# Packing of the upper triangle moved from GpSimd to ScalarE in two-row pieces, with the last store's packing shared with VectorE

A Trainium2 kernel in raw Bass, reviewed for correctness before it was run.

## The reference

~~~python
import numpy as np
import jax
import jax.numpy as jnp
def _softmax(x, axis=-1):
    return jax.nn.softmax(x, axis=axis)
def _gelu(x):
    return jax.nn.gelu(x, approximate=True)
def _silu(x):
    return jax.nn.silu(x)
def _sigmoid(x):
    return jax.nn.sigmoid(x)
def _layernorm(x, axis=-1, eps=1e-05):
    m = jnp.mean(x, axis=axis, keepdims=True)
    v = jnp.var(x, axis=axis, keepdims=True)
    return (x - m) / jnp.sqrt(v + eps)
def _scatter_add(tgt, idx, src, axis=0):
    return tgt.at[idx].add(src)
def _segment_sum(src, seg, n):
    return jax.ops.segment_sum(src, seg, n)
kernel_name = 'mk_rec_standalone_d1_rec_r8_6679c5'
def setup_inputs(seed: int=0):
    np.random.seed(seed)
    _w = jnp.asarray
    def _rec_inputs():
        import jax
        import jax.numpy as jnp
        _rk = jax.random.key(seed)
        r_x = 0.00021031 + 1.00007 * jax.random.normal(jax.random.fold_in(_rk, 1), (2048, 64, 128), jnp.float32)
        return r_x
    r_x = _rec_inputs()
    def _L0_rec_setup():
        import jax, jax.numpy as jnp
        import numpy as np
        NUM_FEATURES = 64
        _IU, _JU = np.triu_indices(NUM_FEATURES, k=1)
        key = jax.random.key(seed)
        x = jax.random.normal(key, (512, NUM_FEATURES, 128), dtype=jnp.float32)
        return {'x': x}
    _L0_rec_all = _L0_rec_setup()
    _L0_rec_in = {k: v for k, v in _L0_rec_all.items() if k in ()}
    del _L0_rec_all
    return {'r_x': r_x}
def reference(r_x):
    import jax
    import jax.numpy as jnp
    def _L0_rec_ref(x):
        import jax, jax.numpy as jnp
        import numpy as np
        NUM_FEATURES = 64
        _IU, _JU = np.triu_indices(NUM_FEATURES, k=1)
        gram = jnp.einsum('bfd,bgd->bfg', x, x)
        return gram[:, _IU, _JU]
    y = _L0_rec_ref(r_x)
    return y
_drawn_inputs = setup_inputs
def setup_inputs(seed=0):
    import zlib
    import numpy as np
    out = dict(_drawn_inputs(seed))
    spreads = {}
    factors = {}
    for name, (base, spread) in spreads.items():
        noise = np.random.default_rng([zlib.crc32(name.encode()), seed]).standard_normal(out[name].shape)
        drawn = base * np.exp(spread * noise) if base else spread * noise
        out[name] = jnp.asarray(drawn.astype(out[name].dtype))
    for name, factor in factors.items():
        out[name] = (out[name] * factor).astype(out[name].dtype)
    return out
~~~

## The kernel before

This version passed the check below.

~~~python
def build(nc, x, out):
    import concourse.mybir as mybir
    from contextlib import ExitStack
    fp32 = mybir.dt.float32
    ALU = mybir.AluOpType
    P = 128
    BLK = 32
    B, F, D = x.shape
    NOUT = out.shape[1]
    FPP = 8
    UB = P * FPP // F
    PAIRS = UB // 2
    UNITS = B // UB
    GU = BLK // PAIRS
    SG = 4
    PARTS = 2
    SU = SG * GU
    STORES = UNITS // SU
    HF = F // 2
    TH = FPP // 2
    XS, TS, XTS, QS = 8, 4, 8, 2
    BODY = QS * SU
    TURNS = UNITS // BODY
    assert BODY % XS == BODY % XTS == 0 and UNITS == TURNS * BODY
    BG = BODY // GU
    BT = BG * (GU - 1)
    BS = BODY // SU
    NT = GU - 1
    AHEAD = (2, 8, 8, 8, 8)
    assert AHEAD[-1] - AHEAD[0] == 2 * NT
    N0 = sum(F - 1 - i for i in range(HF))
    N1 = NOUT - N0
    NBLK = (P // BLK) ** 2
    x_units = x.rearrange("(u b) (g t) d -> u (b g) (t d)", b=UB, t=FPP)
    out_stores = out.rearrange("(s g b h) n -> s h b g n", g=SG, b=BLK, h=2)
    with ExitStack() as ctx:
        def sb(name, shape):
            return ctx.enter_context(nc.sbuf_tensor(name, shape, fp32))
        def sem(name):
            return ctx.enter_context(nc.semaphore(name))
        x_sb = sb("x_sb", [P, XS, FPP * D])
        xt_sb = sb("xt_sb", [P, XTS, UB * F])
        square = sb("square", [P, QS, SG, HF * F])
        upper = sb("upper", [P, QS, SG, N0])
        lower = sb("lower", [P, QS, SG, N1])
        ident = sb("ident", [P, P])
        xt_ps = ctx.enter_context(nc.psum_tensor("xt_ps", [P, TS, TH, P], fp32))
        gram_ps = ctx.enter_context(nc.psum_tensor("gram_ps", [P, BLK, F], fp32))
        ident_zeroed = sem("ident_zeroed")
        ident_ready = sem("ident_ready")
        loaded = [sem(f"loaded{s}") for s in range(XS)]
        transposed = sem("transposed")
        moved = sem("moved")
        blocked = sem("blocked")
        grams = sem("grams")
        swapped = sem("swapped")
        waited = sem("waited")
        packed = sem("packed")
        stored = [sem(f"stored{s}") for s in range(QS)]
        block = ctx.enter_context(nc.Block())
        def known(turn):
            return isinstance(turn, int)
        def turns(eng, body):
            body(0)
            with eng.Fori(1, TURNS) as turn:
                body(turn)
        @block.gpsimd
        def _(pool):
            nc.gpsimd.memset(ident[:, :], 0.0).then_inc(ident_zeroed, 1)
            pool.wait_ge(ident_zeroed, 1)
            nc.gpsimd.affine_select(out=ident[:, :], in_=ident[:, :], compare_op=ALU.not_equal, fill=1.0,
                                    base=0, pattern=[[-1, P]], channel_multiplier=1).then_inc(ident_ready, 1)
            def pool_wait(semaphore, value):
                pool.wait_ge(semaphore, value)
                pool.sem_inc(waited, 1)
            def pack(turn, s, g0, g1):
                pool_wait(swapped, (turn * BS + s) * SG + g1)
                if not (known(turn) and turn == 0):
                    pool_wait(stored[s], turn * 64)
                for rows, j0, count in ((upper, 0, HF), (lower, HF, HF - 1)):
                    at = 0
                    for i in range(count):
                        n = F - 1 - j0 - i
                        start = i * F + j0 + i + 1
                        last = nc.gpsimd.tensor_copy(rows[:, s, g0:g1, at:at + n], square[:, s, g0:g1, start:start + n])
                        at += n
                last.then_inc(packed, 1)
            def body(turn):
                for s in range(BS):
                    pack(turn, s, 0, SG)
            body(0)
            with pool.Fori(1, TURNS - 1) as turn:
                body(turn)
            pack(TURNS - 1, 0, 0, SG)
            for p in range(PARTS):
                pack(TURNS - 1, BS - 1, p * SG // PARTS, (p + 1) * SG // PARTS)
        @block.sync
        def _(sp):
            def body(turn):
                for k in range(BODY):
                    if not (known(turn) and k < XS):
                        g, u = (k - XS) // GU, k % GU
                        if u < NT:
                            sp.wait_ge(transposed, 2 * (turn * BT + g * NT + u + 1))
                        else:
                            sp.wait_ge(blocked, (turn * BG + g + 1) * NBLK)
                    sp.dma_start(x_sb[:, k % XS, :], x_units[turn * BODY + k]).then_inc(loaded[k % XS], 16)
            turns(sp, body)
        @block.tensor
        def _(pe):
            def transpose_half(turn, k2):
                k, half = k2 // 2 // NT * GU + k2 // 2 % NT, k2 % 2
                if half == 0:
                    pe.wait_ge(loaded[k % XS], 16 * (turn * (BODY // XS) + k // XS + 1))
                if not (known(turn) and turn * 2 * BT + k2 < TS):
                    pe.wait_ge(moved, turn * 2 * BT + k2 - TS + 1)
                for t in range(TH):
                    c = (half * TH + t) * D
                    last = nc.tensor.transpose(xt_ps[:, k2 % TS, t, :], x_sb[:, k % XS, c:c + D], ident[:, :])
                last.then_inc(transposed, 1)
            def gram_unit(turn, k):
                g, u = k // GU, k % GU
                if u < NT:
                    pe.wait_ge(moved, 2 * (turn * BT + g * NT + u + 1))
                else:
                    pe.wait_ge(blocked, (turn * BG + g + 1) * NBLK)
                if k % GU == 0 and not (known(turn) and turn * BODY + k == 0):
                    pe.wait_ge(swapped, turn * BG + k // GU)
                for m in range(PAIRS):
                    for h in range(2):
                        xb = xt_sb[:, k % XTS, (2 * m + h) * F:(2 * m + h + 1) * F]
                        last = nc.tensor.matmul(gram_ps[h * F:(h + 1) * F, k % GU * PAIRS + m, :], xb, xb,
                                                start=True, stop=True)
                last.then_inc(grams, 1)
            def group(turn, g, final=False):
                for u in range(GU):
                    for ahead in range(AHEAD[u], AHEAD[u + 1]):
                        k2 = 2 * g * NT + ahead
                        if k2 < 2 * BT:
                            transpose_half(turn, k2)
                        elif not final:
                            transpose_half(turn + 1, k2 - 2 * BT)
                    gram_unit(turn, g * GU + u)
            pe.wait_ge(ident_ready, 1)
            for k2 in range(AHEAD[0]):
                transpose_half(0, k2)
            for g in range(BG):
                group(0, g)
            with pe.Fori(1, TURNS - 1) as turn:
                for g in range(BG):
                    group(turn, g)
            for g in range(BG):
                group(TURNS - 1, g, final=True)
        @block.scalar
        def _(act):
            def move_half(turn, k, half):
                act.wait_ge(transposed, 2 * (turn * BT + k // GU * NT + k % GU) + half + 1)
                k2 = 2 * (k // GU * NT + k % GU) + half
                if half == 0 and not (known(turn) and turn * BODY + k < XTS):
                    act.wait_ge(grams, turn * BODY + k - XTS + 1)
                nc.scalar.copy(xt_sb[:, k % XTS, :].rearrange("d (c t) -> d t c", t=FPP)[:, half * TH:(half + 1) * TH, :],
                               xt_ps[:, k2 % TS, :, :]).then_inc(moved, 1)
            def store(turn, s, g0, g1):
                for h in range(2):
                    for p0, rows, cols in ((0, upper, slice(0, N0)), (HF, lower, slice(N0, NOUT))):
                        p0 += h * F
                        act.dma_start(out_stores[turn * BS + s, h, :, g0:g1, cols],
                                      rows[p0:p0 + BLK, s, g0:g1, :]).then_inc(stored[s], 16)
            def body(turn):
                for k in range(BODY):
                    if k % GU < NT:
                        for half in range(2):
                            move_half(turn, k, half)
                    if k % SU == SU // 2 and not (known(turn) and turn == 0):
                        act.wait_ge(packed, ((turn - 1) * BS + k // SU + 1))
                        store(turn - 1, k // SU, 0, SG)
            turns(act, body)
            act.wait_ge(packed, STORES - 1)
            store(TURNS - 1, BS - 2, 0, SG)
            for p in range(PARTS):
                act.wait_ge(packed, STORES + p)
                store(TURNS - 1, BS - 1, p * SG // PARTS, (p + 1) * SG // PARTS)
            for s in range(QS):
                act.wait_ge(stored[s], 64 * (TURNS + (s == BS - 1) * (PARTS - 1)))
        @block.vector
        def _(dve):
            def swap_group(turn, g):
                dve.wait_ge(grams, (turn * BG + g + 1) * GU)
                s, a = g // SG, g % SG
                if a == 0 and not (known(turn) and turn == 0):
                    dve.wait_ge(packed, (turn * BS + s - QS + 1))
                nc.vector.transpose(square[:, s, a, :].rearrange("p (i j) -> p j i", j=F),
                                    gram_ps.rearrange("p b j -> p j b")).then_inc(swapped, 1)
            def block_unit(turn, g):
                k = g * GU + GU - 1
                dve.wait_ge(loaded[k % XS], 16 * (turn * (BODY // XS) + k // XS + 1))
                if not (known(turn) and turn * BODY + k < XTS):
                    dve.wait_ge(grams, turn * BODY + k - XTS + 1)
                for r in range(P // BLK):
                    for c in range(P // BLK):
                        src = x_sb[r * BLK:(r + 1) * BLK, k % XS, :].rearrange("b (t d) -> b t d", t=FPP)
                        dst = xt_sb[c * BLK:(c + 1) * BLK, k % XTS, r * BLK * FPP:(r + 1) * BLK * FPP]
                        nc.vector.transpose(dst.rearrange("d (b t) -> d t b", t=FPP),
                                            src[:, :, c * BLK:(c + 1) * BLK]).then_inc(blocked, 1)
            def body(turn):
                for g in range(BG):
                    swap_group(turn, g)
                    if g + 1 < BG:
                        block_unit(turn, g + 1)
                    else:
                        block_unit(turn + 1, 0)
            block_unit(0, 0)
            body(0)
            with dve.Fori(1, TURNS - 1) as turn:
                body(turn)
            for g in range(BG):
                swap_group(TURNS - 1, g)
                if g + 1 < BG:
                    block_unit(TURNS - 1, g + 1)
_IN = "r_x"
def kernel(**inputs):
    import numpy as np
    import concourse.bacc as bacc
    from concourse import mybir
    from concourse.bass_utils import run_bass_kernel_spmd
    a = np.ascontiguousarray(inputs[_IN])
    batches, features, _ = a.shape
    nc = bacc.Bacc("TRN2", target_bir_lowering=False, num_devices=1)
    x = nc.dram_tensor("x", a.shape, mybir.dt.float32, kind="ExternalInput").ap()
    out = nc.dram_tensor("out", (batches, features * (features - 1) // 2), mybir.dt.float32,
                         kind="ExternalOutput").ap()
    build(nc, x, out)
    r = run_bass_kernel_spmd(nc, [{"x": a}], core_ids=[0])
    return r.results[0]["out"]
~~~

## The change

The change takes the triangle packing off GpSimd. ScalarE now does it, in 33 pieces per store, most of which copy two adjacent rows with one access pattern, and a quarter of the pieces follows each group's PSUM moves. A two-row piece writes one element too many, and the next piece of the same half overwrites it. For the last store, ScalarE packs the first two groups and VectorE packs the other two, so that the tail is shorter.

~~~diff
--- before.py
+++ after.py
@@ -12,9 +12,9 @@
     PAIRS = UB // 2
     UNITS = B // UB
     GU = BLK // PAIRS
     SG = 4
-    PARTS = 2
+    LAST = SG // 2
     SU = SG * GU
     STORES = UNITS // SU
     HF = F // 2
     TH = FPP // 2
@@ -29,8 +29,11 @@
     AHEAD = (2, 8, 8, 8, 8)
     assert AHEAD[-1] - AHEAD[0] == 2 * NT
     N0 = sum(F - 1 - i for i in range(HF))
     N1 = NOUT - N0
+    PIECES = [(half, i, 2) for i in range(0, HF - 2, 2) for half in (0, 1)]
+    PIECES += [(0, HF - 2, 1), (1, HF - 2, 1), (0, HF - 1, 1)]
+    NP = len(PIECES)
     NBLK = (P // BLK) ** 2
     x_units = x.rearrange("(u b) (g t) d -> u (b g) (t d)", b=UB, t=FPP)
     out_stores = out.rearrange("(s g b h) n -> s h b g n", g=SG, b=BLK, h=2)
     with ExitStack() as ctx:
@@ -53,48 +56,43 @@
         moved = sem("moved")
         blocked = sem("blocked")
         grams = sem("grams")
         swapped = sem("swapped")
-        waited = sem("waited")
         packed = sem("packed")
+        packed_last = sem("packed_last")
         stored = [sem(f"stored{s}") for s in range(QS)]
         block = ctx.enter_context(nc.Block())
         def known(turn):
             return isinstance(turn, int)
         def turns(eng, body):
             body(0)
             with eng.Fori(1, TURNS) as turn:
                 body(turn)
+        def pack(eng, copy, done, before, s, g0, g1, lo, hi):
+            for piece in range(lo, hi):
+                half, i, count = PIECES[piece]
+                rows, j0 = ((upper, 0), (lower, HF))[half]
+                if before is not None:
+                    eng.wait_ge(done, before + piece - 1)
+                elif piece >= 2:
+                    eng.wait_ge(done, piece - 1)
+                n = F - 1 - j0 - i
+                at = sum(F - 1 - j0 - r for r in range(i))
+                start = i * F + j0 + i + 1
+                if count == 1:
+                    src = square[:, s, g0:g1, start:start + n]
+                    dst = rows[:, s, g0:g1, at:at + n]
+                else:
+                    src = square[:, s, g0:g1, start:start + 2 * (F + 1)].rearrange(
+                        "p a (r j) -> p a r j", r=2)[:, :, :, 0:n]
+                    dst = rows[:, s, g0:g1, at:at + 2 * n].rearrange("p a (r j) -> p a r j", r=2)
+                copy(dst, src).then_inc(done, 1)
         @block.gpsimd
         def _(pool):
             nc.gpsimd.memset(ident[:, :], 0.0).then_inc(ident_zeroed, 1)
             pool.wait_ge(ident_zeroed, 1)
             nc.gpsimd.affine_select(out=ident[:, :], in_=ident[:, :], compare_op=ALU.not_equal, fill=1.0,
                                     base=0, pattern=[[-1, P]], channel_multiplier=1).then_inc(ident_ready, 1)
-            def pool_wait(semaphore, value):
-                pool.wait_ge(semaphore, value)
-                pool.sem_inc(waited, 1)
-            def pack(turn, s, g0, g1):
-                pool_wait(swapped, (turn * BS + s) * SG + g1)
-                if not (known(turn) and turn == 0):
-                    pool_wait(stored[s], turn * 64)
-                for rows, j0, count in ((upper, 0, HF), (lower, HF, HF - 1)):
-                    at = 0
-                    for i in range(count):
-                        n = F - 1 - j0 - i
-                        start = i * F + j0 + i + 1
-                        last = nc.gpsimd.tensor_copy(rows[:, s, g0:g1, at:at + n], square[:, s, g0:g1, start:start + n])
-                        at += n
-                last.then_inc(packed, 1)
-            def body(turn):
-                for s in range(BS):
-                    pack(turn, s, 0, SG)
-            body(0)
-            with pool.Fori(1, TURNS - 1) as turn:
-                body(turn)
-            pack(TURNS - 1, 0, 0, SG)
-            for p in range(PARTS):
-                pack(TURNS - 1, BS - 1, p * SG // PARTS, (p + 1) * SG // PARTS)
         @block.sync
         def _(sp):
             def body(turn):
                 for k in range(BODY):
@@ -159,37 +157,55 @@
                 if half == 0 and not (known(turn) and turn * BODY + k < XTS):
                     act.wait_ge(grams, turn * BODY + k - XTS + 1)
                 nc.scalar.copy(xt_sb[:, k % XTS, :].rearrange("d (c t) -> d t c", t=FPP)[:, half * TH:(half + 1) * TH, :],
                                xt_ps[:, k2 % TS, :, :]).then_inc(moved, 1)
-            def store(turn, s, g0, g1):
+            def pack_part(turn, s, part):
+                if part == 0:
+                    act.wait_ge(swapped, (turn * BS + s + 1) * SG)
+                    if not (known(turn) and turn == 0):
+                        act.wait_ge(stored[s], turn * 64)
+                before = None if known(turn) and turn == 0 and s == 0 else (turn * BS + s) * NP
+                pack(act, nc.scalar.copy, packed, before, s, 0, SG, part * NP // SG, (part + 1) * NP // SG)
+            def store_half(turn, s, g0, g1, half):
+                p0, rows, cols = ((0, upper, slice(0, N0)), (HF, lower, slice(N0, NOUT)))[half]
                 for h in range(2):
-                    for p0, rows, cols in ((0, upper, slice(0, N0)), (HF, lower, slice(N0, NOUT))):
-                        p0 += h * F
-                        act.dma_start(out_stores[turn * BS + s, h, :, g0:g1, cols],
-                                      rows[p0:p0 + BLK, s, g0:g1, :]).then_inc(stored[s], 16)
+                    q0 = h * F + p0
+                    act.dma_start(out_stores[turn * BS + s, h, :, g0:g1, cols],
+                                  rows[q0:q0 + BLK, s, g0:g1, :]).then_inc(stored[s], 16)
+            def store(turn, s, g0, g1, pieces):
+                act.wait_ge(packed, pieces)
+                for half in range(2):
+                    store_half(turn, s, g0, g1, half)
             def body(turn):
-                for k in range(BODY):
-                    if k % GU < NT:
+                for g in range(BG):
+                    for u in range(NT):
                         for half in range(2):
-                            move_half(turn, k, half)
-                    if k % SU == SU // 2 and not (known(turn) and turn == 0):
-                        act.wait_ge(packed, ((turn - 1) * BS + k // SU + 1))
-                        store(turn - 1, k // SU, 0, SG)
+                            move_half(turn, g * GU + u, half)
+                    s, part = g // SG, g % SG
+                    if part == 0 and not (known(turn) and turn == 0):
+                        store(turn - 1, s, 0, SG, (turn * BS + s - 1) * NP)
+                    if s > 0:
+                        pack_part(turn, s - 1, part)
+                    elif not (known(turn) and turn == 0):
+                        pack_part(turn - 1, BS - 1, part)
             turns(act, body)
-            act.wait_ge(packed, STORES - 1)
-            store(TURNS - 1, BS - 2, 0, SG)
-            for p in range(PARTS):
-                act.wait_ge(packed, STORES + p)
-                store(TURNS - 1, BS - 1, p * SG // PARTS, (p + 1) * SG // PARTS)
+            t, s = TURNS - 1, BS - 1
+            store(t, s - 1, 0, SG, (STORES - 1) * NP)
+            act.wait_ge(stored[s], t * 64)
+            pack(act, nc.scalar.copy, packed, (STORES - 1) * NP, s, 0, LAST, 0, NP)
+            store(t, s, 0, LAST, STORES * NP)
+            act.wait_ge(packed_last, NP)
+            for half in range(2):
+                store_half(t, s, LAST, SG, half)
             for s in range(QS):
-                act.wait_ge(stored[s], 64 * (TURNS + (s == BS - 1) * (PARTS - 1)))
+                act.wait_ge(stored[s], 64 * (TURNS + (s == BS - 1)))
         @block.vector
         def _(dve):
             def swap_group(turn, g):
                 dve.wait_ge(grams, (turn * BG + g + 1) * GU)
                 s, a = g // SG, g % SG
                 if a == 0 and not (known(turn) and turn == 0):
-                    dve.wait_ge(packed, (turn * BS + s - QS + 1))
+                    dve.wait_ge(packed, (turn * BS + s - QS + 1) * NP)
                 nc.vector.transpose(square[:, s, a, :].rearrange("p (i j) -> p j i", j=F),
                                     gram_ps.rearrange("p b j -> p j b")).then_inc(swapped, 1)
             def block_unit(turn, g):
                 k = g * GU + GU - 1
@@ -216,8 +232,11 @@
             for g in range(BG):
                 swap_group(TURNS - 1, g)
                 if g + 1 < BG:
                     block_unit(TURNS - 1, g + 1)
+            dve.wait_ge(swapped, STORES * SG)
+            dve.wait_ge(stored[BS - 1], (TURNS - 1) * 64)
+            pack(dve, nc.vector.tensor_copy, packed_last, None, BS - 1, LAST, SG, 0, NP)
 _IN = "r_x"
 def kernel(**inputs):
     import numpy as np
     import concourse.bacc as bacc
~~~

## The check

The check is the build for the chip, then a run in the instruction-level simulator with its race detector on. The run must end, and the outputs must be finite and agree with the reference within bounds. The ways it can end:

A. it passes
B. a data race: two accesses to the same memory (SBUF, PSUM or DRAM) that nothing orders, a PSUM bank conflict among them
C. a semaphore race: a wait that different increments can meet, or an increment or clear that is not ordered with a wait and can change what the wait sees
D. deadlock or hang: instructions wait on each other for ever, whether the build finds the cycle, the simulator stops, or the run times out
E. NaN or inf turns up in an output or on the way
F. wrong values: finite, but they differ from the reference by more than the check allows
G. a read of memory that was never written or still holds another tile's data, or an access out of bounds
H. the build refuses the kernel: no space, an operand or instruction that the hardware rules do not allow, or a check of the builder such as low-precision accumulation
I. the chip stops the program with an error

## The review, before the run

The sizes are UNITS=128, GU=4, SG=4, BODY=32, TURNS=4, BG=8, BT=24, BS=2, STORES=8, N0=1520, N1=496 and NP=33. The part bounds `part * NP // SG` are 0, 8, 16, 24, 33, so every piece is issued once.

**Piece geometry.** Row i+1 starts 65 elements after row i, which matches `2 * (F + 1)` split with r=2. Row i+1 has n-1 valid elements but n are copied. The extra source element is column 0 of row i+2, which is written and finite. It lands on the first element of packed row i+2.
- Lower half, i=28: n=3, at=490, end 496=N1. The extra element is at 495, and `(1, HF - 2, 1)` rewrites it (at=495, source 1983, column 63).
- Upper half, i=28: the extra element is at 1455, where row 30 starts.
- The largest source slice ends at 1983 of 2048.

**Overlapping writes on one engine.** The halves alternate, so piece p overlaps only piece p-2. `eng.wait_ge(done, before + piece - 1)` means pieces 0..p-2 are complete. The tail pieces 30, 31 and 32 also fit. When `before` is None, the `piece >= 2` branch gives the same guarantee. The explicit wait is needed here, since nothing else in the kernel orders two overlapping writes inside one `pack` call.

**square.** VectorE writes it and ScalarE reads it after `act.wait_ge(swapped, (turn * BS + s + 1) * SG)`. VectorE's reuse waits for `(turn * BS + s - QS + 1) * NP`, which is exactly the end of the pack two stores earlier.

**upper and lower.** Part 0 waits for `stored[s]` at `turn * 64`. That store was issued earlier on ScalarE itself: store (turn-1, 0) at g=0, and store (turn-1, 1) at g=4. Four DMAs of 16 make 64. At turn 1, `pack_part(turn - 1, BS - 1, part)` waits for 0, which is trivially met. The store waits are (2·turn-1)·33 and 2·turn·33, both the right totals.

**Deadlock.** At g=4 ScalarE needs swaps 0..3 of the turn. These need group 3's grams, whose moves ScalarE has already made. Swap 4 needs the pack that ScalarE finishes at g=3, and that pack does not depend on swap 4. Moving group g+1 needs transposes that PE issues after group g's grams, which need only swap g-1. No cycle is left. The VectorE tail waits for stored[1]=192, and those stores were issued by turn 3, g=4.

**The place that deserves least trust.** The tail calls `pack(act, nc.scalar.copy, packed, (STORES - 1) * NP, s, 0, LAST, 0, NP)` with no wait on `swapped`. It reads groups 28 and 29.
- ScalarE's last move waited for transposed ≥ 2·(72+21+2)+2 = 192.
- PE issues transposes 188..191 at the head of group 31, after group 30's grams.
- Those grams waited for swapped ≥ 24+6 = 30, so swaps 0..29 are complete.

The order is therefore real, through PE, and `LAST = 2` is exactly what it covers. A detector that follows ordering through a third engine accepts it. VectorE's concurrent writes go to groups 30 and 31, at disjoint addresses.

**Last store.** VectorE waits for its own swapped=32 and for stored[1]=192, then packs groups 2:4 under `packed_last`. ScalarE waits for 33 before those DMAs. Further increments of stored[1] come only after ScalarE itself has seen 192, so VectorE's wait cannot be met by the wrong ones. Final counts are stored[0]=256 and stored[1]=192+64+64=320, equal to `64 * (TURNS + (s == BS - 1))`.

**Safe in a line each.**
- `packed` has ScalarE as its only incrementer (7·33+33=264), and `packed_last` has only VectorE.
- The operands have three free dimensions, are fp32, lie in SBUF and start at partition 0.
- SBUF allocations and PSUM use are unchanged.
- GpSimd keeps only the identity, which `ident_ready` guards.
- The copies are plain fp32, so the numerics are unchanged.
- More register-valued waits in ScalarE's loop are a small build risk.

Chances: A 87%, B 5%, C 2%, D 2%, E 0.5%, F 1%, G 0.5%, H 1.5%, I 0.5%.

Forecast: A

## The result

The version passed the check.

## Why

No earlier try and no run with a part left out is shown. The evidence is one pass before the change and one pass after it. The reasons below come from counting in the code.

**The extra element of a two-row piece.** The view `start:start + 2 * (F + 1)` with `r=2` gives rows 65 elements apart, and both rows copy n elements although the second has n-1 valid ones. The surplus lands on the first element of packed row i+2, which the next piece of the same half rewrites. Because `for half in (0, 1)` alternates, that piece comes two places later.

`eng.wait_ge(done, before + piece - 1)` requires the first piece-1 copies, numbers 0 to piece-2, so the earlier write is finished. A threshold one lower would leave no wait between the two writes inside one `pack` call; if the surplus landed last, it would replace a valid value. The final single-row pieces repair the last surplus: lower element 495 is rewritten by `(1, HF - 2, 1)`. A two-row piece there would run one element past the 496 columns.

**Buffer reuse.** `square[:, s]` is refilled only after `dve.wait_ge(packed, (turn * BS + s - QS + 1) * NP)`. At turn 1, s=0 this is 33, all of store 0's pieces; without `NP` it would be 1, and this wait would no longer cover the pack. An indirect order would remain: the swap waits for grams of group 8, which need moves that ScalarE issues after store 0's last piece. `upper` and `lower` are guarded by `act.wait_ge(stored[s], turn * 64)` at part 0, four DMAs of 16 per store. The parts cover pieces 0–8, 8–16, 16–24 and 24–33, so none is lost.

**Waits that ScalarE now makes itself.** At the start of a later turn, ScalarE waits for all eight swaps of the previous turn. Swap 7 needs group 7's grams, whose moves ScalarE has already issued, and VectorE has already built that group's unit 3. At g=4 the swap it waits for is swap 3, which does not depend on the pack about to start. Swap 4 waits for the pack that ScalarE finishes at g=3. No cycle closes.

**The tail on ScalarE.** `pack(act, nc.scalar.copy, packed, (STORES - 1) * NP, s, 0, LAST, 0, NP)` has no direct wait on `swapped`. It reads groups 28 and 29.
- ScalarE's last move waited for `transposed` ≥ 192.
- PE issues the last four `transpose_half` steps, which bring the count to 192, at the head of group 31.
- Before that, group 30's first gram waited for `swapped` ≥ 30.

Swaps 0 to 29 are therefore finished. With `LAST = 3` the pack would also read group 30, whose swap this chain does not cover, and that would be a race.

**The tail on VectorE.** It waits for 32 swaps and for `stored[1]` at 192, then writes groups 2 and 3 only. It has its own semaphore: `packed` totals 264 from ScalarE alone and `packed_last` totals 33 from VectorE alone. Had both engines used `packed`, a threshold could be met by a mixture of their increments. The last store issues twice as many DMAs, and `64 * (TURNS + (s == BS - 1))` counts them: 320 on `stored[1]`.

**What the evidence does not settle.** No time is shown for either version, so whether the move off GpSimd helps is not run. The slips named above are not run either. The pass shows agreement within bounds, not equality of bits.

## On a chip

Each overlapping pair of piece writes has a semaphore wait between its members; the Trainium skill's VectorE page reports same-engine reads of fresh data coming back stale on trn2 without one, so the code does not lean on that. Nothing shown is a run of this version on a chip, so its speed and behaviour there stay open.

## The review in hindsight

The forecast was right. The step that decided it was the chain for the tail pack: it found that no `swapped` wait guards groups 28 and 29, then counted from `transposed` ≥ 192 back through PE to `swapped` ≥ 30, and saw that `LAST = 2` fits exactly. The threshold `before + piece - 1` against the overlap distance of two was the other deciding count.

Two steps were thinner than they could be. "means pieces 0..p-2 are complete" needs the copies to complete in issue order on each engine, and the review did not say what supports that; the Trainium skill's PSUM page calls the ScalarE and VectorE queues strict FIFO. The deadlock argument covered g=4, the moves of the next group and the tail, but not the start of a turn, where ScalarE waits for the previous turn's last swap. No cycle arises there either, so the conclusion stands. The review's 1983 for the largest source slice holds for the two-row pieces; the single upper row 31 ends at exactly 2048, still in bounds.

## What to carry to other kernels

When copies deliberately write past their valid range and rely on a later copy to repair it, work out how many instructions separate the two and check the wait threshold against that distance, the last pieces included. When work moves onto an engine that other engines wait for, redo the wait graph at each point where the new waits sit, including the turn boundary. Where a wait is missing, look for an order through a third engine and count exactly how far it reaches. Keep one incrementing engine per semaphore when work is split between two engines.
